# A change to a kernel

A Trainium2 kernel in raw Bass. Each change is traced through the code before it is run; then its result is given, and at the end why.

## The inputs

From the reference program:

~~~python
kernel_name = 'mk_decoder_postln_d2_seqx_r8_f2d658'
~~~

The reference program's inputs, by name, type and shape:

~~~text
x: float32 [4, 256, 256]
ctx_512: float32 [4, 256, 64]
L0_attn_slope_rate: float32 [16, 1, 1]
L0_attn_W_qkvu: float32 [1024, 256]
L0_attn_W_out: float32 [256, 256]
L0_xattn_W_k: float32 [64, 64]
L0_xattn_b_k: float32 [64]
L0_xattn_ln_gamma: float32 [256]
L0_xattn_ln_beta: float32 [256]
L0_ffn_W_router: float32 [256, 8]
L0_ffn_W_gate: float32 [256, 688]
L0_ffn_W_up: float32 [256, 688]
L0_ffn_W_down: float32 [688, 256]
L0_ffn_sA_gate: float32 [256, 8]
L0_ffn_sB_gate: float32 [8, 688]
L0_ffn_sA_up: float32 [256, 8]
L0_ffn_sB_up: float32 [8, 688]
L0_ffn_sA_down: float32 [688, 8]
L0_ffn_sB_down: float32 [8, 256]
L0_ffn_A_gate: float32 [8, 256, 8]
L0_ffn_B_gate: float32 [8, 8, 688]
L0_ffn_A_up: float32 [8, 256, 8]
L0_ffn_B_up: float32 [8, 8, 688]
L0_ffn_A_down: float32 [8, 688, 8]
L0_ffn_B_down: float32 [8, 8, 256]
L0_ffn_expert_bias: float32 [8]
L1_attn_w_norm: float32 [256]
L1_attn_W_in: float32 [256, 1024]
L1_attn_conv_w: float32 [4, 512]
L1_attn_conv_b: float32 [512]
L1_attn_W_xp: float32 [512, 160]
L1_attn_W_dt: float32 [128, 512]
L1_attn_b_dt: float32 [512]
L1_attn_A_log: float32 [512, 16]
L1_attn_D: float32 [512]
L1_attn_W_out: float32 [512, 256]
L1_ffn_router_w: float32 [16, 256]
L1_ffn_w_gate: float32 [16, 256, 176]
L1_ffn_w_up: float32 [16, 256, 176]
L1_ffn_w_down: float32 [16, 176, 256]
L1_ffn_sh_gate: float32 [256, 704]
L1_ffn_sh_up: float32 [256, 704]
L1_ffn_sh_down: float32 [704, 256]
L1_ffn_sh_gate_w: float32 [256, 1]
~~~

## The kernel

This version passes the check below. Parts that the changes do not touch are left out, as marked.

~~~python
from contextlib import ExitStack
import concourse.bass as bass
from concourse import mybir
F32 = mybir.dt.float32
BF16 = mybir.dt.bfloat16
ALU = mybir.AluOpType
ACT = mybir.ActivationFunctionType
AX_X = mybir.AxisListType.X
P = 128
B, S, D = 4, 256, 256
TT, KT = S // P, D // P
H0, HD0 = 16, 16
CD = 64
E0, RANK, DFF = 8, 8, 688
E0S = E0 + 1
LR = E0S * RANK
MT0 = -(-DFF // P)
DI, NS, DTR, NCONV = 512, 16, 128, 4
DT = DI // P
NK = NS // 2
NSTEP = 2 * NK
HQ, HKV, HD1 = 32, 8, 8
HG = HQ // HKV
E1, TOP1, IE, ISH = 16, 4, 176, 704
MTE = E1 * IE // P
MTS = -(-ISH // P)
MT1 = MTE + MTS
MW_RING = 5
NEG = -1e30
C_IDENT, C_DIST, C_CAUSAL, C_HEADMASK, C_PARTID, C_END = 0, 128, 384, 640, 648, 680
V_WN, V_CW, V_CB, V_BDT, V_D, V_ALOG, V_BK, V_BCS, V_END = 0, 2, 18, 22, 26, 30, 94, 95, 96
R_GAMMA, R_BETA, R_BK, R_EB, R_SLOPE, R_END = 0, 256, 512, 576, 584, 600
PAIRS = [f"at{i}" for i in range(H0 // 2)]
FFN_G = [f"fg{m}" for m in range(MT0)]
STEPS = [f"s{n}" for n in range(NSTEP)]
BMAX = [f"bm{i}" for i in range(HQ // 2)]
BG = [f"bg{g}{c}" for g in range(HKV) for c in "ab"]
BE = [f"be{m}" for m in range(MT1)]
FRONT = (["load", "qkv"] + PAIRS + ["oa", "ob", "xa", "xb", "xc", "xd", "fa1", "fa2", "fa3"] + FFN_G +
         ["fd1", "fd2", "fd3", "m1", "m2", "m3", "m4", "m5", "d1", "d2", "d3", "d4"] + STEPS + ["u1", "u2"])
BACK = ["bq1", "bq2", "bq3"] + BMAX + BG + ["ba1", "ba2", "br1", "br2", "br3"] + BE + ["bout"]
AFTER = {"load": 2, "qkv": 1, "at0": 1, "at1": 1, "at2": 2, "at3": 2, "at5": 3, "at6": 2, "at7": 3, "oa": 2, "ob":
# ... lines 43 to 46 left out
AFTER_PE = {"load": 2, "qkv": 1, "at0": 1, "at1": 2, "at2": 2, "at3": 1, "at5": 3, "at6": 2, "at7": 3, "oa": 2,
# ... lines 48 to 51 left out
AFTER_DVE = {"load": 2, "qkv": 1, "at0": 1, "at1": 1, "at2": 2, "at3": 2, "at5": 3, "at6": 2, "at7": 3, "oa": 2,
# ... lines 53 to 56 left out
def merged(after):
    assert sum(after.values()) == len(BACK)
    back, out = iter(BACK), []
    for ph in FRONT:
        out += [("F", ph)] + [("B", next(back)) for _ in range(after.get(ph, 0))]
    return out
class Steps:
    def __init__(self, sem, known, ahead):
        self.sem, self.known, self.ahead = sem, known, ahead
        self.number, self.count, self.seen = {}, 0, 0
        self.total = known["total"] if known else 1
        self.base = self.total * ahead
    def begin(self):
        if self.count:
            assert self.count == self.seen or not self.seen
            self.seen = self.count
        self.count = 0
    def step(self, name=None):
        self.count += 1
        if name is not None:
            self.number[name] = self.count
        return self.sem
    def at(self, name, b):
        number = self.known["number"][name] if self.known else 1
        return self.sem, b * self.total + (number + self.base)
    def last(self, b):
        return self.sem, b * self.total + (self.count + self.base)
    def end(self, b):
        return self.sem, b * self.total + (self.total + self.base)
def build(nc, ins, out, known):
    ctx = ExitStack()
    with ctx:
        def sb(name, shape, dt=F32):
            return ctx.enter_context(nc.sbuf_tensor(name, shape, dt))
        def sem(name):
            return ctx.enter_context(nc.semaphore(name))
        FA = E0 + 2 * LR
        FDN = D + LR
# ... lines 95 to 120 left out
        pick = sb("pick", [P, 32], BF16)
# ... lines 122 to 131 left out
        x_tok = sb("x_tok", [P, TT, D])
        x_t = sb("x_t", [P, KT, S])
        ctx_t = sb("ctx_t", [CD, S])
        kv_t = sb("kv_t", [CD, S])
        kv = sb("kv", [P, TT, CD])
        o_t = sb("o_t", [CD, S])
        vz = sb("vz", [P, TT, H0, 32])
        xp = sb("xp", [P, TT, D])
        xa = sb("xa", [P, TT, D])
# ... lines 141 to 157 left out
        sres = sb("sres", [P, DT, S])
        delta = sb("delta", [P, DT, S])
        du = sb("du", [P, DT, S])
        dtr = sb("dtr", [P, S])
        bct = sb("bct", [32, S])
        bcr = sb("bcr", [32, S])
        bcm = sb("bcm", [32, S], BF16)
        bcp = sb("bcp", [P, S], BF16)
        arena = sb("arena", [P, 8192 + 2048])
        kz = arena[:, 0:4096].rearrange("p (f v t) -> p f v t", f=KT, v=8)
        A_RING = 6
# ... lines 169 to 175 left out
        en = arena[:, 0:512].rearrange("p (t n) -> p t n", t=TT)
        ee = arena[:, 512:1024].rearrange("p (t n) -> p t n", t=TT)
        hid0 = arena[:, 1024:1024 + MT0 * S].rearrange("p (m n) -> p m n", m=MT0)
        tf = arena[:, 2560:3072].rearrange("p (r n) -> p r n", r=2)
        ta = arena[:, 3072:3584].rearrange("p (r n) -> p r n", r=2)
        zd = arena[:, 3584:3584 + TT * LR].rearrange("p (t n) -> p t n", t=TT)
        zd_t = arena[0:LR, 3840:3840 + S]
        sqj = arena[:, 4096:4608].rearrange("p (t n) -> p t n", t=TT)
        CW = S + NCONV - 1
# ... lines 185 to 192 left out
        hb = arena[:, 0:4096].rearrange("p (r d n) -> p r d n", r=4, d=2)
        b_rep = arena[:, 4096:8192].rearrange("p (k n) -> p k n", k=NK)
        yz = arena[:, 8192:9216].rearrange("p (d n) -> p d n", d=DT)
        x4 = sb("x4", [P, TT, D])
        x5 = sb("x5", [P, TT, D])
        xq = sb("xq", [P, TT, D])
        c_tok = sb("c_tok", [P, TT, CD])
        kr = sb("kr", [P, TT, CD])
        v32 = sb("v32", [P, TT, HKV, 32])
        big = sb("big", [P, 4096], BF16)
        q_sl = big[:, 0:4096].rearrange("p (t h n) -> p (t h) n", t=TT, h=HQ)
        q_tr = big[:, 0:4096].rearrange("p (t h n) -> p t h n", t=TT, h=HQ // 2)
        k_sl = big[:, :].rearrange("p (n v w) -> p n v w", v=2, w=P)
        k_tr = big[:, :].rearrange("p (t n w) -> p t n w", t=TT, w=P)
        probs = big[:, :].bitcast(F32).rearrange("p (r n) -> p r n", r=4)
        q_t = sb("q_t", [P, HQ // 2, S], BF16)
        k_t = sb("k_t", [P, HKV, 2, S], BF16)
        ao = q_t[:, :, :].rearrange("p h t -> p (h t)").bitcast(F32).rearrange("p (g t) -> p g t", g=HKV)
        nmx = sb("nmx", [P, TT, HQ])
        nmb = sb("nmb", [P, TT, HQ], BF16)
        nm_t = sb("nm_t", [P, S], BF16)
        rec = sb("rec", [P, 4, 16])
        st6b = sb("st6b", [P, TT, 6])
        mvb = sb("mvb", [P, TT, 2])
# ... lines 217 to 227 left out
        c_t = sb("c_t", [P, S], BF16)
        crs = ao[:, 0:4, :].rearrange("p (r m) n -> p r m n", r=2)
        thg, hraw = ao[:, 4:6, :], ao[:, 6:8, :]
        spare = k_t[:, :, :, :].rearrange("p g v t -> p (g v t)").bitcast(F32)
        x5t = spare[:, 0:KT * S].rearrange("p (k t) -> p k t", k=KT)
        hid1 = spare[:, KT * S:(KT + 3) * S].rearrange("p (r t) -> p r t", r=3)
        F = [ctx.enter_context(nc.psum_tensor(f"F{i}", [P, 512], F32)) for i in range(4)]
        K = [ctx.enter_context(nc.psum_tensor(f"B{i}", [P, 512], F32)) for i in range(4)]
        def two(bank):
            return bank[:, :].rearrange("p (t n) -> p t n", t=2)
        def halfword(bank):
            return bank[:, :].bitcast(BF16)
        names = ["pe_front", "act_front", "dve_front", "pool_front", "pe_back", "act_back", "dve_back", "pool_back"]
        steps = {n: Steps(sem(n), known.get(n), n.endswith("back")) for n in names}
        pf, af, df, gf, pb, ab, db, gb = (steps[n] for n in names)
# ... lines 243 to 245 left out
        x_in = sem("x_in")
        c_in = sem("c_in")
        mw_in = [sem(f"mw_in{i}") for i in range(MW_RING)]
        out_done = sem("out_done")
        init = sem("init")
        expand_filled = sem("expand_filled")
        init_v = sem("init_v")
        init_a = sem("init_a")
        N_INIT, N_INIT_V, N_INIT_A = 14, 6, 17
        ORDER, ORDER_PE, ORDER_DVE = merged(AFTER), merged(AFTER_PE), merged(AFTER_DVE)
        block = ctx.enter_context(nc.Block())
        def run(eng, front, back, begin_f, begin_b, order):
            def fresh():
                for n in begin_f + begin_b:
                    n.begin()
            for ph in FRONT:
                front(0, ph)
            with eng.Fori(1, B) as b:
                fresh()
                for stream, ph in order:
                    (front if stream == "F" else back)(b if stream == "F" else b - 1, ph)
            fresh()
            for ph in BACK:
                back(B - 1, ph)
            fresh()
        def head(n):
            q, j = divmod(n, 4)
            return 8 * (q // 2) + 2 * j + q % 2
        def later(b):
            return not (isinstance(b, int) and b == 0)
        @block.sync
        def _(sp):
# ... lines 278 to 281 left out
            def load(b):
                row = bass.ds(b, 1)
                sp.dma_start(w_l0, ins["w_l0"]).then_inc(l0_in, 16)
                sp.dma_start(x_tok[:, :, :], ins["x_tok"][row].rearrange("o p t n -> p (o t) n")).then_inc(x_in, 16)
                sp.dma_start(x_t[:, :, :], ins["x_t"][row].rearrange("o p t n -> p (o t) n")).then_inc(x_in, 16)
                sp.dma_start(ctx_t[:, :], ins["ctx_t"][row].rearrange("o p n -> (o p) n")).then_inc(x_in, 16)
            def front(b, ph):
                if ph == "ob":
                    sp.wait_ge(*pf.at("wo", b))
                    sp.dma_start(w_f, ins["w_f"]).then_inc(f_in, 16)
                    if later(b):
                        sp.wait_ge(*gf.at("k_split", b - 1))
                    sp.dma_start(c_tok[:, :, :], ins["c_tok"][bass.ds(b, 1)].rearrange("o p t n -> p (o t) n"))\
                        .then_inc(c_in, 16)
                if ph == "m5" and not (isinstance(b, int) and b == B - 1):
                    sp.wait_ge(*pf.at("down", b))
                    sp.wait_ge(*df.at("x_tok_read", b))
                    load(b + 1)
            def back(b, ph):
                if ph == "bq1":
                    sp.wait_ge(*pb.at(f"down{MT1 - 1}", b - 1))
                    for m in range(MW_RING):
                        sp.dma_start(mw[:, m, :], ins["w_moe"][m]).then_inc(mw_in[m], 16)
                if ph in BE and BE.index(ph) + MW_RING < MT1:
                    m = BE.index(ph)
                    sp.wait_ge(*pb.at(f"down{m}", b))
                    sp.dma_start(mw[:, m % MW_RING, :], ins["w_moe"][m + MW_RING])\
                        .then_inc(mw_in[m % MW_RING], 16)
                if ph == "bout":
                    sp.wait_ge(*db.at("y", b))
                    sp.dma_start(out[bass.ds(b, 1)].rearrange("o (t p) n -> p (o t) n", p=P), x5[:, :, :])\
                        .then_inc(out_done, 16)
            load(0)
            sp.dma_start(w_lb[:, :], ins["w_lb"]).then_inc(weights_in, 16)
            sp.dma_start(w_m[:, :], ins["w_m"]).then_inc(weights_in, 16)
            sp.dma_start(wr1[:, :, :], ins["wr1"]).then_inc(weights_in, 16)
            for ph in FRONT:
                front(0, ph)
# ... lines 320 to 324 left out
            for ph in BACK:
                back(B - 1, ph)
            sp.wait_ge(out_done, 16 * B)
        @block.gpsimd
        def _(pool):
            g = nc.gpsimd
            g.memset(vz[:, :, :, :], 0.0).then_inc(init, 1)
            g.memset(ones[:, :], 1.0).then_inc(init, 1)
            g.memset(minus_half[:, :], -0.5).then_inc(init, 1)
            g.memset(bi0[:, :, :], NEG).then_inc(init, 1)
            g.memset(tr0[:, :, :], NEG).then_inc(init, 1)
            g.memset(pr1[:, :, :], -1.0).then_inc(init, 1)
            g.memset(tr1[:, :, :], -1.0).then_inc(init, 1)
            g.memset(w9[:, :, :], 1.0 / RANK).then_inc(init, 1)
            g.memset(cb[:, :, :], 0.0).then_inc(init, 1)
            g.memset(v32[:, :, :, :], 0.0).then_inc(init, 1)
            pool.wait_ge(init, 10)
            g.memset(v32[:, :, :, HD1:HD1 + 1], 1.0).then_inc(init, 1)
            for t in (bcp, nm_t, c_t):
                g.memset(t[:, :], 0.0).then_inc(init, 1)
            pool.wait_ge(init, N_INIT)
            for i, s_ in enumerate((pb, gb, db, ab)):
                g.memset(x4[:, 0, i:i + 1], 0.0).then_inc(s_.sem, s_.total)
            def fill_expand():
                g.memset(expand[:, :], 0.5).then_inc(expand_filled, 1)
                for k in range(3):
                    r = slice(32 * k, 32 * k + 32)
                    n = E1 * IE
                    pool.wait_ge(expand_filled, 1 + 3 * k)
                    g.affine_select(out=expand[r, 0:n], in_=expand[r, 0:n], compare_op=ALU.is_ge, fill=0.0, base=0,
                                    pattern=[[1, n]], channel_multiplier=-IE).then_inc(expand_filled, 1)
                    pool.wait_ge(expand_filled, 2 + 3 * k)
                    g.affine_select(out=expand[r, 0:n], in_=expand[r, 0:n], compare_op=ALU.is_ge, fill=0.0,
                                    base=IE - 1, pattern=[[-1, n]], channel_multiplier=IE).then_inc(expand_filled, 1)
# ... lines 359 to 362 left out
            def settle():
                g.tensor_tensor(idle_g[:, :], ones[:, :], ones[:, :], ALU.mult).then_inc(gf.step(), 1)
            def rsqrt(dst, src, wait, steps_, name):
                pool.wait_ge(*wait)
                g.tensor_tensor(dst[:, :], src[:, :], minus_half[:, :], ALU.pow).then_inc(steps_.step(name), 1)
            def scan_input(b, n):
                dp, k = divmod(n, NK)
                if dp == 0:
                    pool.wait_ge(*af.at(f"rep{k}", b))
                if n == 0:
                    pool.wait_ge(*df.at("du", b))
                if n >= 4:
                    pool.wait_ge(*pf.at(f"y{n - 4}", b))
                g.tensor_tensor(hb[:, n % 4, :, :].rearrange("p d (s t) -> p d s t", s=2),
                                du[:, 2 * dp:2 * dp + 2, :].unsqueeze(2).to_broadcast([P, 2, 2, S]),
                                b_rep[:, k, :].rearrange("p (s t) -> p s t", s=2).unsqueeze(1)
                                .to_broadcast([P, 2, 2, S]), ALU.mult)\
                    .then_inc(gf.step(f"dbu{n}"), 1)
            def front(b, ph):
                if ph in PAIRS:
# ... lines 383 to 387 left out
                    a_ = att[:, n % A_RING, :]
                    g.tensor_tensor(a_[:, 0:S], a_[:, 0:S], decay[:, h, :], ALU.mult).then_inc(gf.step(), 1)
                    g.tensor_tensor(a_[:, S:S + P], a_[:, S:S + P], decay[:, h, 0:P], ALU.mult)\
                        .then_inc(gf.step(f"a{n}"), 1)
                if ph == "ob":
                    rsqrt(rs, ve, df.at("ve_o", b), gf, "rs_o")
# ... lines 394 to 402 left out
                if ph == "m1":
                    rsqrt(rs, ve, df.at("ve_rms", b), gf, "rs_rms")
                if ph == "m2":
                    pool.wait_ge(*pb.at("av7", b - 1))
                    pool.wait_ge(c_in, b * 16 + 16)
                    settle()
                    g.memset(big[:, :], 0.0).then_inc(gf.step("zero_k"), 1)
                    g.tensor_copy(v32[:, :, :, 0:HD1], c_tok[:, :, :].rearrange("p t (g d) -> p t g d", d=HD1))\
                        .then_inc(gf.step("v32"), 1)
                    flat = c_tok[:, :, :].rearrange("p t c -> p (t c)")
                    krf = kr[:, :, :].rearrange("p t c -> p (t c)")
                    kr3 = kr[:, :, :].rearrange("p t (g d) -> p (t g) d", d=HD1)
                    g.tensor_scalar(krf, flat, float(HD1) ** -0.5, None, ALU.mult).then_inc(gf.step(), 1)
                    def slot(v, j):
                        return k_sl[:, :, v, v * 64 + 8 * j:v * 64 + 8 * j + 8]
                    for part, slots in enumerate(((0, 2, 5), (1, 3), (4,))):
                        pool.wait_ge(*gf.last(b))
                        settle()
                        g.tensor_copy(slot(0, slots[0]), kr3).then_inc(gf.step(), 1)
                        pool.wait_ge(*gf.last(b))
                        settle()
                        for v in range(2):
                            for j in slots[1 - v:]:
                                ins_ = g.tensor_copy(slot(v, j), slot(0, slots[0]))
                                ins_.then_inc(gf.step("k_split" if part == 2 else None), 1)
                        if part < 2:
                            g.tensor_tensor(kr3, kr3, slot(0, slots[0]), ALU.subtract).then_inc(gf.step(), 1)
                if ph == "d4":
                    scan_input(b, 0)
                    scan_input(b, 1)
# ... lines 433 to 436 left out
            def back(b, ph):
                if ph == "ba2":
                    rsqrt(rsb, veb, db.at("ve_ln5", b), gb, "rs_ln5")
                if ph in BE:
                    m = BE.index(ph)
                    pool.wait_ge(*ab.at(f"cr{m // 2}", b))
                    pool.wait_ge(*db.at(f"gu{m}", b))
                    if m >= 3:
                        pool.wait_ge(*pb.at(f"down{m - 3}", b))
                    g.tensor_tensor(hid1[:, m % 3, :], hraw[:, m % 2, :], crs[:, (m // 2) % 2, m % 2, :], ALU.mult)\
                        .then_inc(gb.step(f"hid{m}"), 1)
                if ph == "bout":
                    rsqrt(rsb, veb, db.at("ve_ln6", b), gb, "rs_ln6")
            run(pool, front, back, [gf], [gb], ORDER)
        @block.scalar
        def _(act):
# ... lines 453 to 459 left out
            def copy(dst, src, steps_, name, **kw):
                a.activation(dst, src, ACT.Copy, **kw).then_inc(steps_.step(name), 1)
# ... lines 462 to 575 left out
            def scan_decay(b, n):
                dp, k = divmod(n, NK)
                for i in range(2):
                    if n >= 1:
                        act.wait_ge(*df.at(f"scan{n - 1}_{i}", b))
                    d = 2 * dp + i
                    for s in range(2):
                        j = d * NS + 2 * k + s
                        ins_ = a.activation(two(F[i])[:, s, 1:S], delta[:, d, 1:S], ACT.Exp, scale=a_neg[:, j:j + 1])
                    ins_.then_inc(af.step(f"dA{n}_{i}"), 1)
            def replicate(b, k):
                act.wait_ge(*pf.at(f"rep{k}", b))
                copy(b_rep[:, k, :], F[(k + 1) % 4][:, :], af, f"rep{k}")
            def back(b, ph):
                if ph == "bq1":
                    for i in (0, 2):
                        act.wait_ge(*pb.at(f"kt{i}", b))
                        copy(k_t[:, 2 * i:2 * i + 2, :, :].rearrange("p g v t -> p (g v t)"), halfword(K[i]), ab,
                             f"kt{i}")
                if ph == "bq2":
                    act.wait_ge(*pb.at("kt3", b))
                    act.wait_ge(*df.at("x4", b))
                    xf = x4[:, :, :].rearrange("p t (h d) -> p (t h) d", d=HD1)
                    qf = xq[:, :, :].rearrange("p t (h d) -> p (t h) d", d=HD1)
                    copy(q_sl[:, :, 0:8], xf, ab, "qh")
                    act.wait_ge(*db.at("qr", b))
                    copy(q_sl[:, :, 16:24], qf, ab, "qm")
                    act.wait_ge(*db.at("qr2", b))
                    copy(q_sl[:, :, 40:48], qf, ab, "ql")
                if ph == "bq3":
                    for i in (0, 2):
                        act.wait_ge(*pb.at(f"qt{i}", b))
                        copy(q_t[:, 4 * i:4 * i + 4, :].rearrange("p h t -> p (h t)"), halfword(K[i]), ab, f"qt{i}")
                if ph in BG:
                    gi, half = divmod(BG.index(ph), 2)
                    if gi == 0 and half == 0:
                        act.wait_ge(*pb.at("nm_t", b))
                        copy(nm_t[0:32, :], halfword(K[2])[0:32, 0:S], ab, "nm_t")
                    for j in (2 * half, 2 * half + 1):
                        m = 4 * gi + j
                        act.wait_ge(*pb.at(f"sT{m}", b))
                        if gi >= 1:
                            act.wait_ge(*pb.at(f"av{gi - 1}" if half else f"avh{gi - 1}", b))
                        a.activation(probs[:, m % 4, :], K[m % 2][:, :], ACT.Exp).then_inc(ab.step(f"p{m}"), 1)
                if ph == "br1":
                    act.wait_ge(*pb.at("x5t", b))
                    copy(x5t[:, :, :], two(K[0]), ab, "x5t")
                if ph == "br2":
                    act.wait_ge(*pb.at("lg", b))
                    copy(lg1[:, :, :], two(K[1])[:, :, 0:E1 + 1], ab, "lg1")
                    act.wait_ge(*db.at("nm1", b))
                    for t in range(TT):
                        a.activation(pr1[:, t, 0:E1], lg1[:, t, 0:E1], ACT.Exp, bias=smb[:, t:t + 1],
                                     accum_out=smb[:, 2 + t:3 + t]).then_inc(ab.step(f"pr{t}"), 1)
                    a.activation(smb[:, 4:6], lg1[:, :, E1:E1 + 1].rearrange("p t o -> p (t o)"), ACT.Tanh, scale=0.5)\
                        .then_inc(ab.step("tsg"), 1)
                if ph == "br3":
                    act.wait_ge(*pb.at("c_t", b))
                    copy(c_t[0:96, :], halfword(K[2])[0:96, 0:S], ab, "c_t")
                if ph in BE:
                    m = BE.index(ph)
                    p = m // 2
                    act.wait_ge(*pb.at(f"gu{m}", b))
                    if m >= 2:
                        act.wait_ge(*db.at(f"gu{m - 2}", b))
                    a.activation(thg[:, m % 2, :], K[m % 2][:, 0:S], ACT.Tanh, scale=0.5)\
                        .then_inc(ab.step(f"th{m}"), 1)
                    if m % 2 == 0:
                        act.wait_ge(*pb.at(f"cr{p}", b))
                        if p >= 2:
                            act.wait_ge(*gb.at(f"hid{2 * p - 3}", b))
                        copy(crs[:, p % 2, :, :], two(K[2]), ab, f"cr{p}")
            run(act, front, back, [af], [ab], ORDER)
        @block.tensor
        def _(pe):
            t_ = nc.tensor
            def mm(dst, lhsT, rhs, start, stop):
                return t_.matmul(dst, lhsT, rhs, start=start, stop=stop, skip_group_check=True)
            def turn(bank, src, steps_, name):
                for k in range(KT):
                    for t in range(TT):
                        last = t_.transpose(bank[:, k * S + t * P:k * S + t * P + P], src[:, t, k * P:k * P + P],
                                            ident[:, :])
                last.then_inc(steps_.step(name), 1)
            def project(bank, w, cols, src, steps_, name):
                for i, c in enumerate(cols):
                    for k in range(KT):
                        last = mm(bank[:, i * S:i * S + S], w[:, k, c:c + P], src[:, k, :], k == 0, k == KT - 1)
                last.then_inc(steps_.step(name), 1)
            def linear_av(b, q):
                f, par = q // 2, q % 2
                for s in range(TT):
                    for j in range(4):
                        r = (4 * q + j) % A_RING
                        w = att[:, r, 0:S] if s == 0 else att[:, r, S:S + P]
                        last = t_.matmul(F[3][32 * j:32 * j + 32, f * S + s * P:f * S + S],
                                         vz[:, s, 8 * f + 2 * j + par, :], w,
                                         start=(par == 0 and s == 0), stop=(par == 1 and s == 1),
                                         skip_group_check=True)
                last.then_inc(pf.step(f"av{q}"), 1)
            def spread(bank, j, name):
                for s in range(2):
                    last = mm(bank[:, s * S:s * S + S], pick[:, j + s:j + s + 1].to_broadcast([P, P]), bcp[:, :],
                              True, True)
                last.then_inc(pf.step(name), 1)
            def replicate(b, k):
                if k == 0:
                    pe.wait_ge(*df.at("bcp", b))
                    pe.wait_ge(*af.at("bct", b))
                if k >= 4:
                    pe.wait_ge(*af.at(f"rep{k - 4}", b))
                spread(F[(k + 1) % 4], 2 * k, f"rep{k}")
            def spread_c(b, n):
                if n == 0:
                    pe.wait_ge(*af.at("rep5", b))
                else:
                    pe.wait_ge(*df.at(f"hc{n - 1}", b))
                spread(F[2], NS + 2 * (n % NK), f"c{n}")
            def gate_up(m):
                for u, w in enumerate((wgate, wup)):
                    for k in range(KT):
                        mm(F[3 * (m % 2)][:, u * S:u * S + S], w[:, k, m * P:m * P + P], xt[:, k, :],
                           k == 0 and u == 0, False)
            def down0(m):
                for t in range(TT):
                    last = mm(F[1 + t][:, 0:FDN], hid0[:, m, t * P:t * P + P], wdown[:, m, :],
                              m == 0, m == MT0 - 1)
                return last
            def sum_states(b, n):
                dp, k = divmod(n, NK)
                if n == 0:
                    pe.wait_ge(*af.at(f"rep{NK - 1}", b))
                if n == NK:
                    pe.wait_ge(*df.at("y_read0", b))
                pe.wait_ge(*df.at(f"hc{n}", b))
                for i in range(2):
                    for s in range(2):
                        last = mm(F[3][:, i * S:i * S + S], ident[:, :], hb[:, n % 4, i, s * S:s * S + S],
                                  k == 0 and i == 0 and s == 0, k == NK - 1 and s == 1)
                last.then_inc(pf.step(f"y{n}"), 1)
            def scan_out(b, i):
                pe.wait_ge(*df.at(f"yz{i}", b))
                for d in (2 * i, 2 * i + 1):
                    for t in range(TT):
                        last = mm(F[0][:, t * D:t * D + D], yz[:, d, t * P:t * P + P], wmo[:, d, :],
                                  d == 0 and t == 0, d == DT - 1)
                return last
# ... lines 723 to 895 left out
            def attend(b, g, t):
                if t == 0 and g >= 2:
                    pe.wait_ge(*db.at(f"ao{g - 2}", b))
                for j in range(4):
                    i, v = divmod(j, 2)
                    m = 4 * g + 2 * t + v
                    pe.wait_ge(*ab.at(f"p{m}", b))
                    last = t_.matmul(K[2 + g % 2][32 * j:32 * j + 32, 0:S], v32[:, t, g, :],
                                     probs[:, m % 4, i * S:i * S + S], start=(t == 0), stop=(t == TT - 1),
                                     skip_group_check=True)
                last.then_inc(pb.step(f"av{g}" if t == TT - 1 else f"avh{g}"), 1)
            def expert_down(b, m):
                pe.wait_ge(*gb.at(f"hid{m}", b))
                for t in range(TT):
                    last = mm(K[3][:, t * D:t * D + D], hid1[:, m % 3, t * P:t * P + P],
                              mw[:, m % MW_RING, 2 * D:3 * D],
                              m == 0 and t == 0, m == MT1 - 1)
                last.then_inc(pb.step(f"down{m}"), 1)
            def back(b, ph):
                if ph in ("bq1", "bq3"):
                    if ph == "bq1":
                        pe.wait_ge(*db.end(b - 1))
                        pe.wait_ge(*gf.at("k_split", b))
                    else:
                        pe.wait_ge(*db.at("qsl", b))
                        pe.wait_ge(*ab.at("ql", b))
                    name, src = ("kt", k_tr) if ph == "bq1" else ("qt", q_tr)
                    for i in range(4):
                        hw = halfword(K[i])
                        for h in range(4):
                            for t in range(TT):
                                last = t_.transpose(hw[:, h * S + t * P:h * S + t * P + P],
                                                    src[:, t, 4 * i + h, :], ident_bf[:, :])
                        last.then_inc(pb.step(f"{name}{i}"), 1)
                if ph in BMAX:
                    for c in range(2):
                        n = 2 * BMAX.index(ph) + c
                        s, hp = divmod(n, HQ // 2)
                        if n < 4:
                            if n == 0:
                                pe.wait_ge(*ab.at("qt2", b))
                                pe.wait_ge(*db.at("qt3", b))
                        else:
                            pe.wait_ge(*db.at(f"mx{n - 4}", b))
                        mm(K[n % 4][:, :], q_t[:, hp, s * P:s * P + P],
                           k_t[:, hp // 2, :, :].rearrange("p v t -> p (v t)"), True, True)\
                            .then_inc(pb.step(f"ms{n}"), 1)
                if ph in BG:
                    g, t = divmod(BG.index(ph), 2)
                    if g == 0 and t == 0:
                        pe.wait_ge(*db.at("nmb", b))
                        hw = halfword(K[2])
                        for i in range(TT):
                            last = t_.transpose(hw[0:32, i * P:i * P + P], nmb[:, i, :], ident_bf[:, :])
                        last.then_inc(pb.step("nm_t"), 1)
                        pe.wait_ge(*ab.at("nm_t", b))
                    for v in range(2):
                        m = 4 * g + 2 * t + v
                        if m >= 2:
                            pe.wait_ge(*ab.at(f"p{m - 2}", b))
                        mm(K[m % 2][:, :], k_t[:, g, v, t * P:t * P + P],
                           q_t[:, 2 * g:2 * g + 2, :].rearrange("p h t -> p (h t)"), True, False)
                        for i in range(2):
                            h = 4 * g + 2 * i + v
                            last = mm(K[m % 2][:, i * S:i * S + S], pick[:, h:h + 1].to_broadcast([P, P]),
                                      nm_t[:, :], False, i == 1)
                        last.then_inc(pb.step(f"sT{m}"), 1)
                    if t == 1:
                        attend(b, g, 0)
                    elif g >= 1:
# ... lines 966 to 1018 left out
        def _(dve):
# ... lines 1020 to 1034 left out
            def own(steps_, b):
                dve.wait_ge(*steps_.last(b))
            def settle():
                v.memset(idle_v[:, :], 0.0)
# ... lines 1039 to 1053 left out
            def ln_front(b, dst, name, mark):
                layernorm(b, xp, dst, df, gf, name, st6, mv, ve, rs)
                df.number[mark] = df.count
            def top(bi, v8, tr, rp, k, width, steps_, b):
                settle()
                for t in range(TT):
                    v.max(v8[:, t, :], bi[:, t, 0:width]).then_inc(steps_.step(), 1)
                own(steps_, b)
                v.tensor_copy(tr[:, :, 0:k], v8[:, :, 0:k]).then_inc(steps_.step(), 1)
                own(steps_, b)
                settle()
                for t in range(TT):
                    v.match_replace(rp[:, t, :], tr[:, t, :], bi[:, t, :], 2 * NEG).then_inc(steps_.step(), 1)
                own(steps_, b)
# ... lines 1068 to 1131 left out
                    v.tensor_reduce(small[:, 0:2], en, AX_X, ALU.max, negate=True).then_inc(df.step("nmx"), 1)
# ... lines 1133 to 1231 left out
                    v.tensor_copy(bcp[64:96, :], bcr[:, :]).then_inc(df.step("bcp"), 1)
# ... lines 1233 to 1271 left out
            def conv_silu(b, i):
                dve.wait_ge(*af.at(f"th_u{i}", b))
                half = slice(512 * i, 512 * i + 512)
                v.scalar_tensor_tensor(u2[:, 2 * i:2 * i + 2, :].rearrange("p d t -> p (d t)"), th_u[:, half], 1.0,
                                       acc[:, half], ALU.add, ALU.mult).then_inc(df.step(f"u2_{i}"), 1)
            def gated_output(b, i):
                dve.wait_ge(*pf.at(f"y{NK * i + NK - 1}", b))
                for d in (2 * i, 2 * i + 1):
                    v.scalar_tensor_tensor(yz[:, d, :], u2[:, d, :], d_half[:, d:d + 1],
                                           two(F[3])[:, d % 2, :], ALU.mult, ALU.add)\
                        .then_inc(df.step(f"y_read{i}"), 1)
                own(df, b)
                y_ = yz[:, 2 * i:2 * i + 2, :]
                v.tensor_tensor(y_, y_, sres[:, 2 * i:2 * i + 2, :], ALU.mult).then_inc(df.step(f"yz{i}"), 1)
            def back(b, ph):
                x4f, xqf, x5f = (x[:, :, :].rearrange("p t n -> p (t n)") for x in (x4, xq, x5))
                if ph == "bq1":
                    for i in (1, 3):
                        dve.wait_ge(*pb.at(f"kt{i}", b))
                        v.tensor_copy(k_t[:, 2 * i:2 * i + 2, :, :].rearrange("p g v t -> p (g v t)"),
                                      halfword(K[i])).then_inc(db.step(f"kt{i}"), 1)
                if ph == "bq3":
                    for i in (1, 3):
                        dve.wait_ge(*pb.at(f"qt{i}", b))
                        v.tensor_copy(q_t[:, 4 * i:4 * i + 4, :].rearrange("p h t -> p (h t)"), halfword(K[i]))\
                            .then_inc(db.step(f"qt{i}"), 1)
                if ph == "bq2":
                    qr = xq[:, :, :].rearrange("p t (h d) -> p (t h) d", d=HD1)
                    xf = x4[:, :, :].rearrange("p t (h d) -> p (t h) d", d=HD1)
                    dve.wait_ge(*ab.at("qh", b))
                    v.tensor_tensor(qr, xf, q_sl[:, :, 0:8], ALU.subtract).then_inc(db.step("qr"), 1)
                    v.tensor_copy(q_sl[:, :, 8:16], q_sl[:, :, 0:8]).then_inc(db.step(), 1)
                    v.tensor_copy(q_sl[:, :, 32:40], q_sl[:, :, 0:8]).then_inc(db.step(), 1)
                    dve.wait_ge(*ab.at("qm", b))
                    v.tensor_tensor(qr, qr, q_sl[:, :, 16:24], ALU.subtract).then_inc(db.step("qr2"), 1)
                    v.tensor_copy(q_sl[:, :, 24:32], q_sl[:, :, 16:24]).then_inc(db.step("qsl"), 1)
                if ph in BMAX:
                    for c in range(2):
                        n = 2 * BMAX.index(ph) + c
                        s, hp = divmod(n, HQ // 2)
                        dve.wait_ge(*pb.at(f"ms{n}", b))
                        v.tensor_reduce(nmx[:, s, 2 * hp:2 * hp + 2], two(K[n % 4]), AX_X, ALU.max, negate=True)\
                            .then_inc(db.step(f"mx{n}"), 1)
                    if ph == BMAX[-1]:
                        own(db, b)
                        v.tensor_copy(nmb[:, :, :], nmx[:, :, :]).then_inc(db.step("nmb"), 1)
                if ph in BG or ph == "ba1":
                    g = BG.index(ph) // 2 - 1 if ph in BG else HKV - 1
                    if g >= 0 and (ph == "ba1" or ph.endswith("a")):
# ... lines 1321 to 1391 left out
def kernel(**inputs):
# ... lines 1393 to 1397 left out
    def tiles(w, rows_=None):
        k, n = w.shape
        t = -(-k // P)
        full = np.zeros((t * P, n), f)
        full[:k] = w
        return full.reshape(t, P, n).transpose(1, 0, 2)
    def wide(w, n):
        full = np.zeros((w.shape[0], n), f)
        full[:, :w.shape[1]] = w
        return full
    def flat(*parts):
        return np.ascontiguousarray(np.concatenate([p.reshape(p.shape[0], -1) for p in parts], axis=1))
    def lora_a(experts, shared):
        return np.concatenate([experts.transpose(1, 0, 2).reshape(shared.shape[0], -1), shared], axis=1)
    def lora_b(experts, shared):
        return np.concatenate([experts.reshape(-1, shared.shape[1]), shared], axis=0)
# ... lines 1414 to 1416 left out
        np.eye(P, dtype=f), np.maximum(m - p, 0).astype(f), (m >= p).astype(f),
        (p // HD0 == np.arange(8)[None, :]).astype(f), (p % 32 == np.arange(32)[None, :]).astype(f)], axis=1)
    bcs = np.where(p < NS, 0.25, 0.5).astype(f)
    def column(v):
        return v.reshape(-1, P).T
# ... lines 1422 to 1445 left out
    def units(experts, shared):
        w = np.zeros((D, MT1 * P), f)
        w[:, :E1 * IE] = experts.transpose(1, 0, 2).reshape(D, -1)
        w[:, E1 * IE:E1 * IE + ISH] = shared
        return w.reshape(KT, P, MT1, P).transpose(2, 1, 0, 3).reshape(MT1, P, -1)
# ... lines 1451 to 1461 left out
    def program(known):
        nc = bacc.Bacc("TRN2", target_bir_lowering=False, num_devices=1)
        ins = {k: nc.dram_tensor("in_" + k, v.shape, mybir.dt.from_np(v.dtype), kind="ExternalInput").ap()
               for k, v in arrays.items()}
        out = nc.dram_tensor("y", (B, S, D), F32, kind="ExternalOutput").ap()
        return nc, build(nc, ins, out, known)
# ... lines 1468 to 1472 left out
~~~

## The check

Each version is built for the chip and then run in the instruction-level simulator with its race detector on. The run must end, and the outputs must be finite and agree with the reference within bounds. A version can fail by a data race, a semaphore race, a deadlock, NaN or inf, wrong values, a read of memory that it has not written, or a refusal by the build. The simulator fills memory that was never written with NaN and refuses most reads of bytes that still belong to an earlier tile.

## Change 1, to the kernel above

~~~diff
--- before.py
+++ after.py
@@ -27,6 +27,7 @@
 MT1 = MTE + MTS
 MW_RING = 5
 NEG = -1e30
+HW = 48
 C_IDENT, C_DIST, C_CAUSAL, C_HEADMASK, C_PARTID, C_END = 0, 128, 384, 640, 648, 680
 V_WN, V_CW, V_CB, V_BDT, V_D, V_ALOG, V_BK, V_BCS, V_END = 0, 2, 18, 22, 26, 30, 94, 95, 96
 R_GAMMA, R_BETA, R_BK, R_EB, R_SLOPE, R_END = 0, 256, 512, 576, 584, 600
@@ -132,9 +133,7 @@
         x_tok = sb("x_tok", [P, TT, D])
         x_t = sb("x_t", [P, KT, S])
         ctx_t = sb("ctx_t", [CD, S])
-        kv_t = sb("kv_t", [CD, S])
         kv = sb("kv", [P, TT, CD])
-        o_t = sb("o_t", [CD, S])
         vz = sb("vz", [P, TT, H0, 32])
         xp = sb("xp", [P, TT, D])
         xa = sb("xa", [P, TT, D])
@@ -158,10 +157,6 @@
         sres = sb("sres", [P, DT, S])
         delta = sb("delta", [P, DT, S])
         du = sb("du", [P, DT, S])
-        dtr = sb("dtr", [P, S])
-        bct = sb("bct", [32, S])
-        bcr = sb("bcr", [32, S])
-        bcm = sb("bcm", [32, S], BF16)
         bcp = sb("bcp", [P, S], BF16)
         arena = sb("arena", [P, 8192 + 2048])
         kz = arena[:, 0:4096].rearrange("p (f v t) -> p f v t", f=KT, v=8)
@@ -176,6 +171,7 @@
         en = arena[:, 0:512].rearrange("p (t n) -> p t n", t=TT)
         ee = arena[:, 512:1024].rearrange("p (t n) -> p t n", t=TT)
         hid0 = arena[:, 1024:1024 + MT0 * S].rearrange("p (m n) -> p m n", m=MT0)
+        kv_t, o_t = arena[0:CD, 3072:3328], arena[0:CD, 3328:3584]
         tf = arena[:, 2560:3072].rearrange("p (r n) -> p r n", r=2)
         ta = arena[:, 3072:3584].rearrange("p (r n) -> p r n", r=2)
         zd = arena[:, 3584:3584 + TT * LR].rearrange("p (t n) -> p t n", t=TT)
@@ -193,6 +189,8 @@
         hb = arena[:, 0:4096].rearrange("p (r d n) -> p r d n", r=4, d=2)
         b_rep = arena[:, 4096:8192].rearrange("p (k n) -> p k n", k=NK)
         yz = arena[:, 8192:9216].rearrange("p (d n) -> p d n", d=DT)
+        dtr, bct, bcr = arena[:, 9216:9472], arena[0:32, 9472:9728], arena[0:32, 9728:9984]
+        bcm = arena[0:32, 9984:10112].bitcast(BF16)
         x4 = sb("x4", [P, TT, D])
         x5 = sb("x5", [P, TT, D])
         xq = sb("xq", [P, TT, D])
@@ -202,15 +200,15 @@
         big = sb("big", [P, 4096], BF16)
         q_sl = big[:, 0:4096].rearrange("p (t h n) -> p (t h) n", t=TT, h=HQ)
         q_tr = big[:, 0:4096].rearrange("p (t h n) -> p t h n", t=TT, h=HQ // 2)
-        k_sl = big[:, :].rearrange("p (n v w) -> p n v w", v=2, w=P)
-        k_tr = big[:, :].rearrange("p (t n w) -> p t n w", t=TT, w=P)
+        k_tok = sb("k_tok", [P, TT, HKV, P], BF16)
+        k_sl = k_tok[:, :, :, :].rearrange("p t g (v w) -> p (t g) v w", v=2)
         probs = big[:, :].bitcast(F32).rearrange("p (r n) -> p r n", r=4)
         q_t = sb("q_t", [P, HQ // 2, S], BF16)
-        k_t = sb("k_t", [P, HKV, 2, S], BF16)
+        k_t = sb("k_t", [P, HKV, S], BF16)
         ao = q_t[:, :, :].rearrange("p h t -> p (h t)").bitcast(F32).rearrange("p (g t) -> p g t", g=HKV)
-        nmx = sb("nmx", [P, TT, HQ])
+        nmx = sb("nmx", [P, TT, 2, HQ // 2])
         nmb = sb("nmb", [P, TT, HQ], BF16)
-        nm_t = sb("nm_t", [P, S], BF16)
+        nm_t = sb("nm_t", [HQ, S], BF16)
         rec = sb("rec", [P, 4, 16])
         st6b = sb("st6b", [P, TT, 6])
         mvb = sb("mvb", [P, TT, 2])
@@ -228,7 +226,7 @@
         c_t = sb("c_t", [P, S], BF16)
         crs = ao[:, 0:4, :].rearrange("p (r m) n -> p r m n", r=2)
         thg, hraw = ao[:, 4:6, :], ao[:, 6:8, :]
-        spare = k_t[:, :, :, :].rearrange("p g v t -> p (g v t)").bitcast(F32)
+        spare = sb("spare", [P, (KT + 3) * S])
         x5t = spare[:, 0:KT * S].rearrange("p (k t) -> p k t", k=KT)
         hid1 = spare[:, KT * S:(KT + 3) * S].rearrange("p (r t) -> p r t", r=3)
         F = [ctx.enter_context(nc.psum_tensor(f"F{i}", [P, 512], F32)) for i in range(4)]
@@ -246,6 +244,7 @@
         x_in = sem("x_in")
         c_in = sem("c_in")
         mw_in = [sem(f"mw_in{i}") for i in range(MW_RING)]
+        nm_in = sem("nm_in")
         out_done = sem("out_done")
         init = sem("init")
         expand_filled = sem("expand_filled")
@@ -302,6 +301,11 @@
                     sp.wait_ge(*pb.at(f"down{MT1 - 1}", b - 1))
                     for m in range(MW_RING):
                         sp.dma_start(mw[:, m, :], ins["w_moe"][m]).then_inc(mw_in[m], 16)
+                if ph == "bg0a":
+                    sp.wait_ge(*ab.at("nm_t", b))
+                    for v in range(2):
+                        sp.dma_start(q_t[64 * v + HW:64 * v + HW + 1, :, :], nm_t[HQ // 2 * v:HQ // 2 * v + HQ // 2, :])\
+                            .then_inc(nm_in, 16)
                 if ph in BE and BE.index(ph) + MW_RING < MT1:
                     m = BE.index(ph)
                     sp.wait_ge(*pb.at(f"down{m}", b))
@@ -338,9 +342,10 @@
             g.memset(w9[:, :, :], 1.0 / RANK).then_inc(init, 1)
             g.memset(cb[:, :, :], 0.0).then_inc(init, 1)
             g.memset(v32[:, :, :, :], 0.0).then_inc(init, 1)
-            pool.wait_ge(init, 10)
+            g.memset(k_tok[:, :, :, :], 1.0).then_inc(init, 1)
+            pool.wait_ge(init, 11)
             g.memset(v32[:, :, :, HD1:HD1 + 1], 1.0).then_inc(init, 1)
-            for t in (bcp, nm_t, c_t):
+            for t in (bcp, c_t):
                 g.memset(t[:, :], 0.0).then_inc(init, 1)
             pool.wait_ge(init, N_INIT)
             for i, s_ in enumerate((pb, gb, db, ab)):
@@ -403,30 +408,29 @@
                 if ph == "m1":
                     rsqrt(rs, ve, df.at("ve_rms", b), gf, "rs_rms")
                 if ph == "m2":
+                    pool.wait_ge(c_in, b * 16 + 16)
+                    pool.wait_ge(*pb.at("kt1", b - 1))
                     pool.wait_ge(*pb.at("av7", b - 1))
-                    pool.wait_ge(c_in, b * 16 + 16)
                     settle()
-                    g.memset(big[:, :], 0.0).then_inc(gf.step("zero_k"), 1)
+                    g.memset(q_sl[:, :, HW:], 0.0).then_inc(gf.step("zero_q"), 1)
                     g.tensor_copy(v32[:, :, :, 0:HD1], c_tok[:, :, :].rearrange("p t (g d) -> p t g d", d=HD1))\
                         .then_inc(gf.step("v32"), 1)
                     flat = c_tok[:, :, :].rearrange("p t c -> p (t c)")
                     krf = kr[:, :, :].rearrange("p t c -> p (t c)")
                     kr3 = kr[:, :, :].rearrange("p t (g d) -> p (t g) d", d=HD1)
                     g.tensor_scalar(krf, flat, float(HD1) ** -0.5, None, ALU.mult).then_inc(gf.step(), 1)
-                    def slot(v, j):
-                        return k_sl[:, :, v, v * 64 + 8 * j:v * 64 + 8 * j + 8]
+                    def slot(j):
+                        return k_sl[:, :, :, 8 * j:8 * j + 8]
                     for part, slots in enumerate(((0, 2, 5), (1, 3), (4,))):
                         pool.wait_ge(*gf.last(b))
                         settle()
-                        g.tensor_copy(slot(0, slots[0]), kr3).then_inc(gf.step(), 1)
-                        pool.wait_ge(*gf.last(b))
-                        settle()
-                        for v in range(2):
-                            for j in slots[1 - v:]:
-                                ins_ = g.tensor_copy(slot(v, j), slot(0, slots[0]))
-                                ins_.then_inc(gf.step("k_split" if part == 2 else None), 1)
+                        for j in slots:
+                            ins_ = g.tensor_copy(slot(j), kr3.unsqueeze(2).to_broadcast([P, TT * HKV, 2, HD1]))
+                            ins_.then_inc(gf.step("k_split" if part == 2 else None), 1)
                         if part < 2:
-                            g.tensor_tensor(kr3, kr3, slot(0, slots[0]), ALU.subtract).then_inc(gf.step(), 1)
+                            pool.wait_ge(*gf.last(b))
+                            settle()
+                            g.tensor_tensor(kr3, kr3, slot(slots[0])[:, :, 0, :], ALU.subtract).then_inc(gf.step(), 1)
                 if ph == "d4":
                     scan_input(b, 0)
                     scan_input(b, 1)
@@ -588,12 +592,10 @@
                 copy(b_rep[:, k, :], F[(k + 1) % 4][:, :], af, f"rep{k}")
             def back(b, ph):
                 if ph == "bq1":
-                    for i in (0, 2):
-                        act.wait_ge(*pb.at(f"kt{i}", b))
-                        copy(k_t[:, 2 * i:2 * i + 2, :, :].rearrange("p g v t -> p (g v t)"), halfword(K[i]), ab,
-                             f"kt{i}")
+                    act.wait_ge(*pb.at("kt0", b))
+                    copy(k_t[:, 0:4, :].rearrange("p g t -> p (g t)"), halfword(K[0]), ab, "kt0")
                 if ph == "bq2":
-                    act.wait_ge(*pb.at("kt3", b))
+                    act.wait_ge(*gf.at("zero_q", b))
                     act.wait_ge(*df.at("x4", b))
                     xf = x4[:, :, :].rearrange("p t (h d) -> p (t h) d", d=HD1)
                     qf = xq[:, :, :].rearrange("p t (h d) -> p (t h) d", d=HD1)
@@ -610,7 +612,7 @@
                     gi, half = divmod(BG.index(ph), 2)
                     if gi == 0 and half == 0:
                         act.wait_ge(*pb.at("nm_t", b))
-                        copy(nm_t[0:32, :], halfword(K[2])[0:32, 0:S], ab, "nm_t")
+                        copy(nm_t[:, :], halfword(K[2])[0:HQ, 0:S], ab, "nm_t")
                     for j in (2 * half, 2 * half + 1):
                         m = 4 * gi + j
                         act.wait_ge(*pb.at(f"sT{m}", b))
@@ -919,8 +921,8 @@
                     else:
                         pe.wait_ge(*db.at("qsl", b))
                         pe.wait_ge(*ab.at("ql", b))
-                    name, src = ("kt", k_tr) if ph == "bq1" else ("qt", q_tr)
-                    for i in range(4):
+                    name, src, banks = ("kt", k_tok, 2) if ph == "bq1" else ("qt", q_tr, 4)
+                    for i in range(banks):
                         hw = halfword(K[i])
                         for h in range(4):
                             for t in range(TT):
@@ -928,18 +930,19 @@
                                                     src[:, t, 4 * i + h, :], ident_bf[:, :])
                         last.then_inc(pb.step(f"{name}{i}"), 1)
                 if ph in BMAX:
-                    for c in range(2):
-                        n = 2 * BMAX.index(ph) + c
-                        s, hp = divmod(n, HQ // 2)
-                        if n < 4:
-                            if n == 0:
-                                pe.wait_ge(*ab.at("qt2", b))
-                                pe.wait_ge(*db.at("qt3", b))
-                        else:
-                            pe.wait_ge(*db.at(f"mx{n - 4}", b))
-                        mm(K[n % 4][:, :], q_t[:, hp, s * P:s * P + P],
-                           k_t[:, hp // 2, :, :].rearrange("p v t -> p (v t)"), True, True)\
-                            .then_inc(pb.step(f"ms{n}"), 1)
+                    n = BMAX.index(ph)
+                    g, s = divmod(n, 2)
+                    if n == 0:
+                        pe.wait_ge(*ab.at("qt2", b))
+                        pe.wait_ge(*db.at("qt3", b))
+                    if n >= 2:
+                        pe.wait_ge(*db.at(f"mx{n - 2}", b))
+                    for i in range(2):
+                        for v in range(2):
+                            r = slice(64 * v, 64 * v + HW)
+                            last = mm(K[2 * (n % 2) + v][:, i * S:i * S + S], q_t[r, 2 * g + i, s * P:s * P + P],
+                                      k_t[r, g, :], True, True)
+                    last.then_inc(pb.step(f"ms{n}"), 1)
                 if ph in BG:
                     g, t = divmod(BG.index(ph), 2)
                     if g == 0 and t == 0:
@@ -948,18 +951,15 @@
                         for i in range(TT):
                             last = t_.transpose(hw[0:32, i * P:i * P + P], nmb[:, i, :], ident_bf[:, :])
                         last.then_inc(pb.step("nm_t"), 1)
-                        pe.wait_ge(*ab.at("nm_t", b))
+                        pe.wait_ge(nm_in, b * 32 + 32)
                     for v in range(2):
                         m = 4 * g + 2 * t + v
+                        r = slice(64 * v, 64 * v + HW + 1)
                         if m >= 2:
                             pe.wait_ge(*ab.at(f"p{m - 2}", b))
-                        mm(K[m % 2][:, :], k_t[:, g, v, t * P:t * P + P],
-                           q_t[:, 2 * g:2 * g + 2, :].rearrange("p h t -> p (h t)"), True, False)
-                        for i in range(2):
-                            h = 4 * g + 2 * i + v
-                            last = mm(K[m % 2][:, i * S:i * S + S], pick[:, h:h + 1].to_broadcast([P, P]),
-                                      nm_t[:, :], False, i == 1)
-                        last.then_inc(pb.step(f"sT{m}"), 1)
+                        mm(K[m % 2][:, :], k_t[r, g, t * P:t * P + P],
+                           q_t[r, 2 * g:2 * g + 2, :].rearrange("p h t -> p (h t)"), True, True)\
+                            .then_inc(pb.step(f"sT{m}"), 1)
                     if t == 1:
                         attend(b, g, 0)
                     elif g >= 1:
@@ -1286,10 +1286,9 @@
             def back(b, ph):
                 x4f, xqf, x5f = (x[:, :, :].rearrange("p t n -> p (t n)") for x in (x4, xq, x5))
                 if ph == "bq1":
-                    for i in (1, 3):
-                        dve.wait_ge(*pb.at(f"kt{i}", b))
-                        v.tensor_copy(k_t[:, 2 * i:2 * i + 2, :, :].rearrange("p g v t -> p (g v t)"),
-                                      halfword(K[i])).then_inc(db.step(f"kt{i}"), 1)
+                    dve.wait_ge(*pb.at("kt1", b))
+                    v.tensor_copy(k_t[:, 4:8, :].rearrange("p g t -> p (g t)"), halfword(K[1]))\
+                        .then_inc(db.step("kt1"), 1)
                 if ph == "bq3":
                     for i in (1, 3):
                         dve.wait_ge(*pb.at(f"qt{i}", b))
@@ -1306,15 +1305,16 @@
                     v.tensor_tensor(qr, qr, q_sl[:, :, 16:24], ALU.subtract).then_inc(db.step("qr2"), 1)
                     v.tensor_copy(q_sl[:, :, 24:32], q_sl[:, :, 16:24]).then_inc(db.step("qsl"), 1)
                 if ph in BMAX:
-                    for c in range(2):
-                        n = 2 * BMAX.index(ph) + c
-                        s, hp = divmod(n, HQ // 2)
-                        dve.wait_ge(*pb.at(f"ms{n}", b))
-                        v.tensor_reduce(nmx[:, s, 2 * hp:2 * hp + 2], two(K[n % 4]), AX_X, ALU.max, negate=True)\
-                            .then_inc(db.step(f"mx{n}"), 1)
+                    n = BMAX.index(ph)
+                    g, s = divmod(n, 2)
+                    dve.wait_ge(*pb.at(f"ms{n}", b))
+                    for i in range(2):
+                        v.tensor_reduce(nmx[:, s, i, 2 * g:2 * g + 2], two(K[2 * (n % 2) + i]), AX_X, ALU.max,
+                                        negate=True).then_inc(db.step(f"mx{n}"), 1)
                     if ph == BMAX[-1]:
                         own(db, b)
-                        v.tensor_copy(nmb[:, :, :], nmx[:, :, :]).then_inc(db.step("nmb"), 1)
+                        v.tensor_copy(nmb[:, :, :], nmx[:, :, :, :].rearrange("p t v h -> p t (v h)"))\
+                            .then_inc(db.step("nmb"), 1)
                 if ph in BG or ph == "ba1":
                     g = BG.index(ph) // 2 - 1 if ph in BG else HKV - 1
                     if g >= 0 and (ph == "ba1" or ph.endswith("a")):
~~~

### Trace

1. The diff in order.
   - HW = 48 is added.
   - kv_t and o_t move to arena[0:64, 3072:3584]. dtr, bct, bcr and bcm move to arena 9216:10112.
   - k_tok gets its own [P,2,8,128] BF16 tensor; k_t shrinks to [P,8,256].
   - nmx becomes [P,2,2,16] and nm_t becomes [32,256].
   - spare leaves k_t, and semaphore nm_in is added.
   - SP gains two DMAs in bg0a, from nm_t into q_t rows 48 and 112.
   - Pool init sets k_tok to ones, and m2 is rewritten with "zero_q".
   - Scalar bq1/bq2, PE transposes, BMAX, BG and Vector bq1/BMAX follow the new layout.

2. SBUF total. Added: spare 5·256·4 = 5120 and k_tok 4096. Removed: 4096 from k_t, 5·1024 for kv_t, o_t, dtr, bct and bcr, and 512 for bcm. The net is −512 bytes per partition, so space closes.

3. Init count. Ten memsets up to v32, plus k_tok, make 11; `pool.wait_ge(init, 11)` matches. The v32 ones column gives 12, bcp and c_t give 14 = N_INIT. Nothing moves.

4. Contents of k_tok. k_sl is [P,16,2,64] and slot(j) covers columns 8j..8j+7 of both halves, so j = 0..5 fills 0..47. Columns 48..63 and 112..127 keep 1.0. Part 0 writes slots 0,2,5, part 1 writes 1,3, part 2 writes 4. Query columns are hi at 0, 8, 32, mid at 16, 24 and low at 40. The products are hh, hm, mh, mm, hl and lh, as before. Is kr3 overwritten while copies still read it? `pool.wait_ge(*gf.last(b))` stands before the subtract and again at the next part. That satisfies the Trainium skill's GPSIMD warning that consecutive Pool instructions need a semaphore wait when they depend across cores.

5. Reuse of k_tok across batches. m2 waits `pb.at("kt1", b - 1)`, the last transpose that reads k_tok. At b = 0 the target is the bare number, met by the prefill of s_.total. PE bq1 waits k_split, which has one increment in part 2 and comes last, so v32 and all slots are covered.

6. big now carries only q and probs. zero_q clears columns 48..63 after av7(b-1), when the probs readers are done. Scalar bq2 waits zero_q before "qh"; Vector follows qh; PE waits ql and qsl. Every column 0..47 is written by qh, qm, ql and the three Vector copies. No unwritten byte reaches the transpose.

7. PE bq1 now fills only K[0] and K[1]; each bank holds 4·256 BF16 = 2 KiB. Copies to k_t[:,0:4] and k_t[:,4:8] take 1024 elements each. Can qt0 overwrite K[0] before kt0 has been copied? PE bq3 waits ab "ql", after kt0 on Scalar, and db "qsl", after kt1 on Vector. The removed kt2 and kt3 have no remaining printed reader. Previous users of K[2] and K[3] are covered by `db.end(b - 1)`.

8. BMAX. n = 0: g = 0, s = 0, banks K[0], K[1]. n = 1: K[2], K[3]. n = 2 waits mx0, whose number is the second of two increments, so both halves were read. n = 15: g = 7, s = 1, K[2], K[3]. Row slices are 0:48 and 64:112, with legal starts 0 and 64. Do two row tiles write one bank? The Trainium skill's PSUM page says that collides; here the v = 0 tile always goes to the even bank and v = 1 to the odd one. Each start flag clears bank bits, but nothing accumulates, so i = 1 does not harm i = 0. First trips wait ab qt2 and db qt3, which cover the qt copies and, in program order, kt0 and kt1.

9. Maximum layout. `nmx[:, s, i, 2 * g:2 * g + 2]` has i as the bank, that is v, and its two values are head pairs 2g and 2g+1. nmb column is 16v+hp, and after the transpose nm_t row is 16v+hp. SP sends rows 16v..16v+15 to q_t row 64v+48, pairs 0..15. The mapping agrees with q_t[r, hp], and k_t row 64v+48 is 1.0, so the 49-row product adds the negative maximum. Removing the pick matmul loses no term.

10. DMA ordering. SP waits ab nm_t. That follows pb nm_t, db nmb, and on Vector qt1 and qt3; Scalar has done qt0 and qt2. So the full-row copies precede the row writes, and BMAX reads only 48 rows. PE waits `nm_in, b * 32 + 32`, the full sum of both DMAs, which is the only value the Trainium skill accepts as landed. At b = 3 that is 128 = 4·32. Next batch's nm_t write follows pb of the later batch, after PE saw both DMAs. The deleted wait on ab nm_t also guarded K[2] before attend; nm_in implies it, since SP issued after that wait.

11. Can SP stall in bg0a for ever? The visible AFTER entries sum to 19 through "oa", exactly bq1..bq3 plus 16 BMAX, and AFTER_PE does too. So bg0a is not before "ob", where SP has already issued w_f and c_tok; the next load is at m5. The SP merged loop itself is left out; with the printed table no cycle appears.

12. DMA operand shapes: destination [1,16,256], source [16,256], 4096 BF16 elements each, no cast, innermost run 256. The partition comes from dim 0 on both sides. The counts agree; whether the builder requires equal rank is not printed, so no fault is proved.

13. sT: m % 2 equals v, so row tile v always uses K[v]. m < 2 is covered by db nmb, after mx14 and mx15 were read; m ≥ 2 waits p{m-2}. ao still overlays q_t, and ao[g] covers pairs 2g and 2g+1, written only after av{g}.

14. Arena views. kv_t and o_t lie over kz and ta; the writers and readers sit in left-out front lines. dtr, bct, bcr and bcm lie beyond yz (8192:9216) and do not overlap each other: 9216:9472, 9472:9728, 9728:9984, 9984:10112 (128 words = 256 BF16). hb and b_rep end at 8192. Views in the left-out lines 185 to 192 may share these columns; that cannot be decided here.

15. Weighing. No printed access is left unordered, and the arithmetic closes. The riskiest new access is the DMA into q_t rows 48 and 112, closed by `pe.wait_ge(nm_in, b * 32 + 32)`. Residual risk is an arena overlap in left-out lines, a race, and next the DMA's rank. The forecast is a pass.

Verdict before the run: it passes the check (chance of passing: 71 in 100).

### Result

The version passed the check.

## Why change 1 passed

A near version produced NaN or inf:

~~~text
NonfiniteError: B0 has 69 nan elements, 0.052642822265625%
~~~

From that version to this one:

~~~diff
--- before.py
+++ after.py
@@ -251,5 +251,5 @@
         init_v = sem("init_v")
         init_a = sem("init_a")
-        N_INIT, N_INIT_V, N_INIT_A = 15, 6, 17
+        N_INIT, N_INIT_V, N_INIT_A = 14, 6, 17
         ORDER, ORDER_PE, ORDER_DVE = merged(AFTER), merged(AFTER_PE), merged(AFTER_DVE)
         block = ctx.enter_context(nc.Block())
@@ -343,7 +343,6 @@
             g.memset(cb[:, :, :], 0.0).then_inc(init, 1)
             g.memset(v32[:, :, :, :], 0.0).then_inc(init, 1)
-            g.memset(big[:, :], 0.0).then_inc(init, 1)
             g.memset(k_tok[:, :, :, :], 1.0).then_inc(init, 1)
-            pool.wait_ge(init, 12)
+            pool.wait_ge(init, 11)
             g.memset(v32[:, :, :, HD1:HD1 + 1], 1.0).then_inc(init, 1)
             for t in (bcp, c_t):
@@ -413,4 +412,6 @@
                     pool.wait_ge(*pb.at("kt1", b - 1))
                     pool.wait_ge(*pb.at("av7", b - 1))
+                    settle()
+                    g.memset(q_sl[:, :, HW:], 0.0).then_inc(gf.step("zero_q"), 1)
                     g.tensor_copy(v32[:, :, :, 0:HD1], c_tok[:, :, :].rearrange("p t (g d) -> p t g d", d=HD1))\
                         .then_inc(gf.step("v32"), 1)
@@ -595,7 +596,5 @@
                     copy(k_t[:, 0:4, :].rearrange("p g t -> p (g t)"), halfword(K[0]), ab, "kt0")
                 if ph == "bq2":
-                    if not later(b):
-                        act.wait_ge(init, N_INIT)
-                    act.wait_ge(*pb.at("av7", b - 1))
+                    act.wait_ge(*gf.at("zero_q", b))
                     act.wait_ge(*df.at("x4", b))
                     xf = x4[:, :, :].rearrange("p t (h d) -> p (t h) d", d=HD1)
~~~

`probs` and `q_sl` are views of the same `big`. Each batch's `probs` writes cover all of it, but query slots fill only columns 0 to 47 of each 64. What keeps the rest clean is `g.memset(q_sl[:, :, HW:], 0.0).then_inc(gf.step("zero_q"), 1)`: it runs every batch behind `pool.wait_ge(*pb.at("av7", b - 1))`, and Scalar's bq2 waits `gf.at("zero_q", b)`. PE then waits `ql`, so the transposes follow the clear. This rule comes from the code.

The near version cleared `big` once at init. From the second batch on, columns 48 to 63 held stale fp32 exponentials read as BF16, whose low halves can be NaN patterns. The message names B0, which is `K[0]`; 69 / 131072 = 0.0526428 %, and 131072 is 128 × 1024, the `halfword` view that `qt0` fills. Batch one or later is likely; the message does not say.

Those NaNs land in transposed rows 48 to 63 and 112 to 127. The row slices stop at `HW`, or take row `HW`, which the `nm_in` DMA overwrites, so no printed matmul reads them. Harm on a chip is unlikely, but not run. Before the change, the "zero_k" memset of `big` in m2 protected these columns each batch.

The trace in hindsight. Step 6 decided it: it has `zero_q` clear columns 48..63 after `av7(b-1)`, with Scalar and PE ordered behind it. It does not say that stale exponentials read as BF16 can be NaN, which is what the near run shows. Step 15 ranked the `nm_in` DMA riskiest instead.



Steps 11, 13 and 14 rest partly on left-out lines: the SP merged loop, the `ao` writes, and the front's arena users. The pass settles, for the builder and simulator, the DMA rank doubt of step 12, the arena overlap doubt of step 14 and the stall doubt of step 11. It settles nothing about the chip.

To carry over. When a buffer's padding columns are cleared, check whether another view of the same bytes overwrites them each loop trip; an fp32 view read back as BF16 can give NaN patterns, so a clear at init protects the first trip only.
